# A change to a kernel

A Trainium2 kernel in raw Bass. Each change is traced through the code before it is run; then its result is given, and at the end why.

## The inputs

The reference program's inputs, by name, type and shape:

~~~text
L0_attn_x: float32 [16, 1024, 256]
L0_attn_W_ret: float32 [256, 256]
L0_attn_b_ret: float32 [256]
L0_attn_ln1_scale: float32 [256]
L0_attn_ln1_bias: float32 [256]
L0_attn_W1: float32 [256, 1024]
L0_attn_b1: float32 [1024]
L0_attn_W2: float32 [1024, 256]
L0_attn_b2: float32 [256]
L0_attn_ln2_scale: float32 [256]
L0_attn_ln2_bias: float32 [256]
L0_ffn_W_fc: float32 [1024, 256]
L0_ffn_ln_w: float32 [1024]
L0_ffn_ln_b: float32 [1024]
L0_ffn_W_proj: float32 [256, 1024]
~~~

## The kernel

This version passes the check below.

~~~python
from contextlib import ExitStack
import concourse.bass as bass
from concourse import mybir
F32 = mybir.dt.float32
F16 = mybir.dt.float16
U32 = mybir.dt.uint32
ALU = mybir.AluOpType
ACT = mybir.ActivationFunctionType
AX_X = mybir.AxisListType.X
P = 128
H = 256
F = 1024
KC = H // P
FC = F // P
TILES = 4
TOK = TILES * P
HALF = 512
NG = 4
LAG = 2
LAG2 = 3
EARLY1 = 1
EARLY = 2
SQ = 3
NORM_SCALE = 2.0 ** 10
PART_SCALE = 2.0 ** 14
GATE_SCALE = 2.0 ** 6
EPS = 1e-5
class Step:
    def __init__(self, pair, offset):
        self.pair, self.offset = pair, offset
    def shift(self, n):
        return Step(self.pair, self.offset + n)
    @property
    def parity(self):
        return self.offset % 2
    def value(self, per, n):
        return self.pair * (2 * per) + (self.offset * per + n)
def preln_retention_ffn_ternary_kernel(nc, x, W_ret, b_ret, ln1_scale, ln1_bias, W1, b1, W2, b2,
                                       ln2_scale, ln2_bias, W_fc, ln_w, ln_b, W_proj, out):
    B, S, _ = x.shape
    BLOCKS = B * S // TOK
    assert S == 2 * TOK and BLOCKS % 2 == 0
    x_flat = x.rearrange("b s d -> (b s) d")
    out_flat = out.rearrange("b s d -> (b s) d")
    with ExitStack() as ctx:
        def sb(name, shape, dt=F32):
            return ctx.enter_context(nc.sbuf_tensor(name, shape, dt))
        def sem(name):
            return ctx.enter_context(nc.semaphore(name))
        wret_hi, wret_lo = sb("wret_hi", [P, KC, H], F16), sb("wret_lo", [P, KC, H], F16)
        w1_hi, w1_lo = sb("w1_hi", [P, KC, F], F16), sb("w1_lo", [P, KC, F], F16)
        w2_hi, w2_lo = sb("w2_hi", [P, FC, H], F16), sb("w2_lo", [P, FC, H], F16)
        qfc = sb("qfc", [P, KC, F], F16)
        qproj = sb("qproj", [P, FC, H], F16)
        wret_raw, w1_raw = sb("wret_raw", [P, KC, H]), sb("w1_raw", [P, KC, F])
        wfc_raw, wproj_raw = sb("wfc_raw", [P, FC, H]), sb("wproj_raw", [P, KC, F])
        bret_col, s1_col, bias1_col = sb("bret_col", [P, KC]), sb("s1_col", [P, KC]), sb("bias1_col", [P, KC])
        b1_col, lnw_col, lnb_col = sb("b1_col", [P, FC]), sb("lnw_col", [P, FC]), sb("lnb_col", [P, FC])
        s1_row, hbias_row, b2_row = sb("s1_row", [P, H]), sb("hbias_row", [P, H]), sb("b2_row", [P, H])
        s2_row, bias2_row = sb("s2_row", [P, H]), sb("bias2_row", [P, H])
        cs_row, bp_row = sb("cs_row", [P, H]), sb("bp_row", [P, H])
        gate_col = sb("gate_col", [P, FC])
        ident, ones = sb("ident", [P, P]), sb("ones", [P, P])
        halves = sb("halves", [P, TOK])
        expo = sb("expo", [P, TILES])
        abs_sum = sb("abs_sum", [P, 2])
        thr, nthr = sb("thr", [P, 2]), sb("nthr", [P, 2])
        peak, peak_all = sb("peak", [P, 5]), sb("peak_all", [P, 5])
        pow2, ipow2 = sb("pow2", [P, 5]), sb("ipow2", [P, 5])
        part_inv = sb("part_inv", [P, 5])
        w1_peak, w1_inv = sb("w1_peak", [P, KC]), sb("w1_inv", [P, KC])
        ret_scale, w1_scale, w2_scale, gate_back = (sb(n, [P, 1]) for n in
                                                    ("ret_scale", "w1_scale", "w2_scale", "gate_back"))
        x_in, x_bias = sb("x_in", [P, 2, TILES, H]), sb("x_bias", [P, 2, TILES, H])
        x0, hs, xhat = sb("x0", [P, TILES, H]), sb("hs", [P, TILES, H]), sb("xhat", [P, TILES, H])
        h_res = sb("h_res", [P, 2, TILES, H])
        z = sb("z", [P, TILES, H])
        x1, x2 = sb("x1", [P, 2, TILES, H]), sb("x2", [P, TILES, H])
        g2 = sb("g2", [P, FC, TOK])
        square = sb("square", [P, SQ, TOK])
        g_sum = sb("g_sum", [P, 2, TOK])
        y = sb("y", [P, 2, TILES, H])
        x0T_hi, x0T_lo = sb("x0T_hi", [P, KC, TOK], F16), sb("x0T_lo", [P, KC, TOK], F16)
        xhT_hi, xhT_lo = sb("xhT_hi", [P, KC, TOK], F16), sb("xhT_lo", [P, KC, TOK], F16)
        x2T_hi, x2T_lo = sb("x2T_hi", [P, KC, TOK], F16), sb("x2T_lo", [P, KC, TOK], F16)
        tanh, ret = sb("tanh", [P, KC, TOK]), sb("ret", [P, 2, KC, TOK])
        g1T_hi, g1T_lo = sb("g1T_hi", [P, FC, TOK], F16), sb("g1T_lo", [P, FC, TOK], F16)
        g2T_hi, g2T_lo = sb("g2T_hi", [P, FC, TOK], F16), sb("g2T_lo", [P, FC, TOK], F16)
        def over(buffer, pattern, **sizes):
            return buffer[:].rearrange(pattern, **sizes)
        scratch = [g2[:, 4 * n:4 * n + 4].rearrange("p c n -> p (c n)") for n in range(2)]
        qproj_f = over(y, "p s t n -> p (s t) n")
        w2_raw = over(x1, "p s t n -> p (s t) n")
        lhs_bc = [buffer[:].bitcast(F32).rearrange("p c (e n) -> p (c e) n", n=P)[:, 0:FC] for buffer in (g2T_hi, g2T_lo)]
        LN = ("x", "h", "z", "1")
        bn = {n: sb(f"bn_{n}", [P, TILES, 6]) for n in LN}
        mv = {n: sb(f"mv_{n}", [P, TILES, 2]) for n in LN}
        neg_mean = {n: sb(f"neg_mean_{n}", [P, TILES]) for n in LN}
        var_eps = {n: sb(f"var_eps_{n}", [P, TILES]) for n in LN + ("g",)}
        rstd = {n: sb(f"rstd_{n}", [P, TILES]) for n in LN + ("g",)}
        g_back = sb("g_back", [P, TILES])
        neg_mean_g, mean_sq, mean2 = (sb(n, [P, TILES]) for n in ("neg_mean_g", "mean_sq", "mean2"))
        acc = [ctx.enter_context(nc.psum_tensor(f"acc{j}", [P, 2, H], F32)) for j in range(2)]
        ring = [ctx.enter_context(nc.psum_tensor(f"ring{j}", [P, HALF], F32)) for j in range(NG)]
        front = [ctx.enter_context(nc.psum_tensor(f"front{j}", [P, HALF], F32)) for j in range(2)]
        w_loaded, q_loaded, v_loaded = sem("w_loaded"), sem("q_loaded"), sem("v_loaded")
        pool_setup, dve_setup, act_setup, pe_setup = (sem(n) for n in
                                                      ("pool_setup", "dve_setup", "act_setup", "pe_setup"))
        x_loaded, y_stored = [sem("x_loaded0"), sem("x_loaded1")], [sem("y_stored0"), sem("y_stored1")]
        bn_done = {n: sem(f"bn_done_{n}") for n in LN}
        mv_done = {n: sem(f"mv_done_{n}") for n in LN}
        st_ready = {n: sem(f"st_ready_{n}") for n in LN + ("g",)}
        rs_done = {n: sem(f"rs_done_{n}") for n in LN + ("g",)}
        x0_ready, xbias_ready = sem("x0_ready"), sem("xbias_ready")
        x0_transposed, x0_hi, x0_lo = sem("x0_transposed"), sem("x0_hi"), sem("x0_lo")
        gates_ready, tanh_ready, scan_ready = sem("gates_ready"), sem("tanh_ready"), sem("scan_ready")
        ret_back, hs_ready = sem("ret_back"), sem("hs_ready")
        xhat_ready, hmul_done, hres_ready = sem("xhat_ready"), sem("hmul_done"), sem("hres_ready")
        xh_transposed, xh_hi, xh_lo = sem("xh_transposed"), sem("xh_hi"), sem("xh_lo")
        up1, gelu1, g1_hi, g1_lo = sem("up1"), sem("gelu1"), sem("g1_hi"), sem("g1_lo")
        down1, z_ready = sem("down1"), sem("z_ready")
        zn_done, zmul_done, x1_ready = sem("zn_done"), sem("zmul_done"), sem("x1_ready")
        x2_ready, x1b_ready, gback_ready = sem("x2_ready"), sem("x1b_ready"), sem("gback_ready")
        x2_transposed, x2_hi, x2_lo = sem("x2_transposed"), sem("x2_hi"), sem("x2_lo")
        up2, gelu2 = sem("up2"), sem("gelu2")
        g2_hi, g2_lo, squared = sem("g2_hi"), sem("g2_lo"), sem("squared")
        g_added, sq_added = sem("g_added"), sem("sq_added")
        g_totals, g_means, g_diff = sem("g_totals"), sem("g_means"), sem("g_diff")
        down2, centred, y_ready = sem("down2"), sem("centred"), sem("y_ready")
        block = ctx.enter_context(nc.Block())
        def steps(engine, step, first, between=None):
            for k in range(-2, first):
                if k == 1 and between:
                    between()
                step(Step(0, k))
            last = BLOCKS - 2
            with engine.Fori(0, (last - first) // 2) as pair:
                step(Step(pair, first), middle=True)
                step(Step(pair, first + 1), middle=True)
            for k in range(last, BLOCKS + 2):
                step(Step(0, k))
        def wait_alone(engine, past, past_value, semaphore, value):
            if not isinstance(value, int):
                engine.compute_val(value)
            engine.wait_ge(past, past_value)
            engine.wait_ge(semaphore, value)
        def runs(k, middle, shift):
            return middle or 0 <= k.offset + shift < BLOCKS
        def add_chunk(engine, b, n, c, src, slots, done, added):
            engine.wait_ge(done, b.value(FC, c + 1))
            if c > 1:
                engine.wait_ge(added, b.value(FC - 1, c - 1))
            engine.tensor_tensor(g_sum[:, n], src[:, 0] if c == 1 else g_sum[:, n], src[:, c % slots], ALU.add)\
                .then_inc(added, 1)
        def half_pairs(b):
            return b.pair + b.offset // 2
        @block.sync
        def _(sp):
            def load(k):
                sp.dma_start(x_in[:, k.parity], x_flat[bass.ts(k.value(1, 0), TOK), :]
                             .rearrange("(t p) d -> p t d", p=P)).then_inc(x_loaded[k.parity], 16)
            load(Step(0, 0))
            for dst, src in ((w1_raw, W1), (w2_raw, W2), (wret_raw, W_ret)):
                sp.dma_start(dst[:], src.rearrange("(c p) d -> p c d", p=P)).then_inc(w_loaded, 16)
            load(Step(0, 1))
            for dst, src in ((wfc_raw, W_fc), (wproj_raw, W_proj)):
                sp.dma_start(dst[:], src.rearrange("(c p) d -> p c d", p=P)).then_inc(q_loaded, 16)
            def step(k, middle=False):
                if runs(k, middle, 3) and runs(k, middle, 1):
                    sp.wait_ge(xbias_ready, k.shift(1).value(1, 1))
                    load(k.shift(3))
                if runs(k, middle, -2):
                    b = k.shift(-2)
                    sp.wait_ge(y_ready, b.value(1, 1))
                    sp.dma_start(out_flat[bass.ts(b.value(1, 0), TOK), :].rearrange("(t p) d -> p t d", p=P),
                                 y[:, b.parity]).then_inc(y_stored[b.parity], 16)
            for k in range(-1, 3):
                step(Step(0, k))
            with sp.Fori(0, (BLOCKS - 3 - 3) // 2) as pair:
                step(Step(pair, 3), middle=True)
                step(Step(pair, 4), middle=True)
            for k in range(BLOCKS - 3, BLOCKS + 2):
                step(Step(0, k))
            for s in y_stored:
                sp.wait_ge(s, 16 * BLOCKS // 2)
        @block.gpsimd
        def _(pool):
            pool.memset(ident[:], 0.0).then_inc(pool_setup, 1)
            pool.memset(ones[:], 1.0).then_inc(pool_setup, 1)
            pool.memset(halves[:], 0.5).then_inc(pool_setup, 1)
            pool.memset(expo[:], -0.5).then_inc(pool_setup, 1)
            pool.wait_ge(pool_setup, 4)
            pool.affine_select(out=ident[:], in_=ident[:], compare_op=ALU.not_equal, fill=1.0,
                               base=0, pattern=[[-1, P]], channel_multiplier=1).then_inc(pool_setup, 1)
            pool.wait_ge(dve_setup, PEAKS)
            pool.partition_all_reduce(peak_all[:], peak[:], P, bass.bass_isa.ReduceOp.max)\
                .then_inc(pool_setup, 1)
            pool.wait_ge(dve_setup, SCALES)
            def inverse_root(n, b):
                pool.wait_ge(st_ready[n], b.value(1, 1))
                pool.tensor_tensor(rstd[n][:], var_eps[n][:], expo[:], ALU.pow).then_inc(rs_done[n], 1)
                wait_alone(pool, pool_setup, 6, rs_done[n], b.value(1, 1))
            def normalise(dst, src, n, done):
                for t in range(TILES):
                    last = pool.tensor_scalar(dst[:, t], src[:, t], neg_mean[n][:, t:t + 1],
                                              rstd[n][:, t:t + 1], ALU.add, ALU.mult)
                last.then_inc(done, 1)
            def over_tiles(row):
                return row[:, None, :].to_broadcast([P, TILES, H])
            def step(k, middle=False):
                if runs(k, middle, -2):
                    b = k.shift(-2)
                    inverse_root("g", b)
                    pool.tensor_scalar(g_back[:], rstd["g"][:], gate_back[:, 0:1], None, ALU.mult)\
                        .then_inc(gback_ready, 1)
                if runs(k, middle, -1):
                    b = k.shift(-1)
                    inverse_root("1", b)
                    normalise(x2, x1[:, b.parity], "1", x2_ready)
                    pool.wait_ge(x2_ready, b.value(1, 1))
                    if not middle and b.offset == 0:
                        pool.wait_ge(dve_setup, SETUP_END)
                    pool.tensor_tensor(x1[:, b.parity], x1[:, b.parity], over_tiles(bp_row), ALU.add)\
                        .then_inc(x1b_ready, 1)
                if runs(k, middle, 1):
                    b = k.shift(1)
                    if not middle and b.offset == 0:
                        pool.wait_ge(x_loaded[0], 16)
                    pool.tensor_tensor(x_bias[:, b.parity], x_in[:, b.parity], over_tiles(bias2_row), ALU.add)\
                        .then_inc(xbias_ready, 1)
                    inverse_root("h", b)
                    normalise(xhat, hs, "h", xhat_ready)
                    pool.wait_ge(xhat_ready, b.value(1, 1))
                    pool.tensor_tensor(h_res[:, b.parity], xhat[:], over_tiles(s1_row), ALU.mult)\
                        .then_inc(hmul_done, 1)
                    pool.wait_ge(hmul_done, b.value(1, 1))
                    pool.tensor_tensor(h_res[:, b.parity], h_res[:, b.parity], over_tiles(hbias_row), ALU.add)\
                        .then_inc(hres_ready, 1)
                if runs(k, middle, 2):
                    b = k.shift(2)
                    inverse_root("x", b)
                    normalise(x0, x_in[:, b.parity], "x", x0_ready)
                if runs(k, middle, -1):
                    for c in range(1, FC):
                        add_chunk(pool, k.shift(-1), 1, c, square, SQ, squared, sq_added)
                if runs(k, middle, 0):
                    inverse_root("z", k)
                    normalise(x1[:, k.parity], z, "z", zn_done)
                    pool.wait_ge(zn_done, k.value(1, 1))
                    pool.tensor_tensor(x1[:, k.parity], x1[:, k.parity], over_tiles(s2_row), ALU.mult)\
                        .then_inc(zmul_done, 1)
                    pool.wait_ge(zmul_done, k.value(1, 1))
                    pool.tensor_tensor(x1[:, k.parity], x1[:, k.parity], x_bias[:, k.parity], ALU.add)\
                        .then_inc(x1_ready, 1)
            steps(pool, step, 2)
        @block.scalar
        def _(act):
            cols = ((s1_col, ln1_scale), (bias1_col, ln1_bias), (b1_col, b1), (lnw_col, ln_w), (lnb_col, ln_b),
                    (bret_col, b_ret))
            rows = ((s1_row, ln1_scale), (hbias_row, ln1_bias), (b2_row, b2), (s2_row, ln2_scale),
                    (bias2_row, ln2_bias))
            for dst, src in cols:
                with nc.allow_non_contiguous_dma("a few hundred elements, once"):
                    act.dma_start(dst[:], src.rearrange("(c p) -> p c", p=P)).then_inc(v_loaded, 16)
            for dst, src in rows:
                act.dma_start(dst[:], src.partition_broadcast(P)).then_inc(v_loaded, 16)
            act.wait_ge(w_loaded, 16 * 3)
            act.wait_ge(dve_setup, SCALES)
            act.activation(wret_hi[:], wret_raw[:], ACT.Copy, scale=part_inv[:, 0:1]).then_inc(act_setup, 1)
            for kc in range(KC):
                act.activation(w1_hi[:, kc], w1_raw[:, kc], ACT.Copy, scale=w1_inv[:, kc:kc + 1])\
                    .then_inc(act_setup, 1)
            act.activation(w2_hi[:], w2_raw, ACT.Copy, scale=part_inv[:, 2:3]).then_inc(act_setup, 1)
            act.wait_ge(q_loaded, 16 * 2)
            for n, raw in enumerate((wfc_raw, wproj_raw)):
                act.activation(scratch[n], raw[:].rearrange("p c d -> p (c d)"), ACT.Abs,
                               accum_out=abs_sum[:, n:n + 1]).then_inc(act_setup, 1)
            def high_parts(b, dst, transposed, done):
                for m in range(KC):
                    act.wait_ge(transposed, b.value(KC, m + 1))
                    act.activation(dst[:, m], front[m][:], ACT.Copy).then_inc(done, 1)
            def gelu_second(b, c):
                act.wait_ge(up2, b.value(FC, c + 1))
                act.activation(g2[:, c], ring[c % NG][:], ACT.Gelu, scale=1.0 / NORM_SCALE).then_inc(gelu2, 1)
            def gelu_and_high(k, c):
                g = ring[c % NG]
                act.wait_ge(up1, k.value(FC, c + 1))
                act.activation(g[:], g[:], ACT.Gelu_apprx_tanh, bias=b1_col[:, c:c + 1],
                               scale=w1_scale[:, 0:1]).then_inc(gelu1, 1)
                act.wait_ge(gelu1, k.value(FC, c + 1))
                act.activation(g1T_hi[:, c], g[:], ACT.Copy, scale=part_inv[:, 4:5]).then_inc(g1_hi, 1)
            def step(k, middle=False):
                for c in range(FC):
                    if runs(k, middle, 0):
                        gelu_and_high(k, c)
                    if c == X0T_AT and runs(k, middle, 1):
                        high_parts(k.shift(1), x0T_hi, x0_transposed, x0_hi)
                    if c == GATES_AT and runs(k, middle, 1):
                        for m in range(KC):
                            act.wait_ge(gates_ready, k.shift(1).value(KC, m + 1))
                            act.activation(tanh[:, m], front[m][:], ACT.Tanh, bias=bret_col[:, m:m + 1],
                                           scale=ret_scale[:, 0:1]).then_inc(tanh_ready, 1)
                    if c == X2T_AT and runs(k, middle, -1):
                        high_parts(k.shift(-1), x2T_hi, x2_transposed, x2_hi)
                if runs(k, middle, -1):
                    gelu_second(k.shift(-1), 0)
                for c in range(FC):
                    if runs(k, middle, -1):
                        b = k.shift(-1)
                        if c + 1 < FC:
                            gelu_second(b, c + 1)
                        act.wait_ge(gelu2, b.value(FC, c + 1))
                        act.activation(g2T_hi[:, c], g2[:, c], ACT.Copy, scale=gate_col[:, c:c + 1])\
                            .then_inc(g2_hi, 1)
                        if c >= SQ:
                            act.wait_ge(sq_added, b.value(FC - 1, max(c - SQ, 1)))
                        act.activation(square[:, c % SQ], g2[:, c], ACT.Square).then_inc(squared, 1)
                    if c == XHAT_AT and runs(k, middle, 1):
                        high_parts(k.shift(1), xhT_hi, xh_transposed, xh_hi)
            steps(act, step, 2)
        @block.vector
        def _(dve):
            count = [0]
            def link(instruction):
                count[0] += 1
                instruction.then_inc(dve_setup, 1)
                dve.wait_ge(dve_setup, count[0])
            def largest(n, src):
                link(dve.tensor_reduce(out=peak[:, n:n + 1], in_=src, axis=AX_X, op=ALU.max,
                                       apply_absolute_value=True))
            dve.wait_ge(v_loaded, 16 * 11)
            dve.wait_ge(w_loaded, 16 * 3)
            link(dve.tensor_reduce(out=w1_peak[:], in_=w1_raw[:], axis=AX_X, op=ALU.max,
                                   apply_absolute_value=True))
            link(dve.tensor_tensor(w1_peak[:], w1_peak[:], s1_col[:], ALU.mult))
            dve.wait_ge(pe_setup, PE_BIAS)
            link(dve.tensor_tensor(b1_col[:], front[0][:, 0:FC], b1_col[:], ALU.add))
            for n, src in enumerate((wret_raw[:].rearrange("p c n -> p (c n)"), w1_peak[:],
                                     w2_raw.rearrange("p c n -> p (c n)"), lnw_col[:], b1_col[:])):
                largest(n, src)
            assert count[0] == PEAKS
            dve.wait_ge(pool_setup, 6)
            link(dve.scalar_tensor_tensor(peak_all[:, 4:5], peak_all[:, 1:2], float(H), peak_all[:, 4:5],
                                          ALU.mult, ALU.add))
            link(dve.tensor_scalar(peak_all[:], peak_all[:], 2.0 ** -60, None, ALU.max))
            link(dve.tensor_single_scalar(pow2[:].bitcast(U32), peak_all[:].bitcast(U32), 0x7F800000,
                                          ALU.bitwise_and))
            link(dve.reciprocal(ipow2[:], pow2[:]))
            link(dve.tensor_scalar(part_inv[:], ipow2[:], PART_SCALE, None, ALU.mult))
            link(dve.tensor_scalar(w1_inv[:], s1_col[:], part_inv[:, 1:2], None, ALU.mult))
            link(dve.tensor_scalar(ret_scale[:], pow2[:, 0:1], 0.5 / (NORM_SCALE * PART_SCALE), None, ALU.mult))
            link(dve.tensor_scalar(w1_scale[:], pow2[:, 1:2], 1.0 / (NORM_SCALE * PART_SCALE), None, ALU.mult))
            link(dve.tensor_scalar(w2_scale[:], pow2[:, 2:3], pow2[:, 4:5], None, ALU.mult))
            link(dve.tensor_scalar(w2_scale[:], w2_scale[:], PART_SCALE ** -2, None, ALU.mult))
            link(dve.tensor_scalar(gate_back[:], pow2[:, 3:4], 1.0 / GATE_SCALE, None, ALU.mult))
            link(dve.tensor_scalar(gate_col[:], lnw_col[:], ipow2[:, 3:4], GATE_SCALE, ALU.mult, ALU.mult))
            link(dve.tensor_scalar(bret_col[:], bret_col[:], 0.5, None, ALU.mult))
            link(dve.tensor_scalar(s1_row[:], s1_row[:], 1.0 / NORM_SCALE, None, ALU.mult))
            link(dve.tensor_tensor(hbias_row[:], hbias_row[:], b2_row[:], ALU.add))
            assert count[0] == SCALES
            dve.wait_ge(act_setup, 1)
            link(dve.scalar_tensor_tensor(wret_lo[:], wret_raw[:], part_inv[:, 0:1], wret_hi[:],
                                          ALU.mult, ALU.subtract))
            for kc in range(KC):
                dve.wait_ge(act_setup, 2 + kc)
                link(dve.scalar_tensor_tensor(w1_lo[:, kc], w1_raw[:, kc], w1_inv[:, kc:kc + 1], w1_hi[:, kc],
                                              ALU.mult, ALU.subtract))
            dve.wait_ge(act_setup, 2 + KC)
            link(dve.scalar_tensor_tensor(w2_lo[:], w2_raw, part_inv[:, 2:3], w2_hi[:], ALU.mult, ALU.subtract))
            assert count[0] == PARTS
            def ternary():
                dve.wait_ge(pe_setup, PE_SUMS)
                link(dve.tensor_scalar(thr[:], ring[0][:, 0:2], 0.5 / (H * F), 0.5e-6, ALU.mult, ALU.add))
                link(dve.tensor_scalar(nthr[:], thr[:], -1.0, None, ALU.mult))
                for n, raw in enumerate((wfc_raw, wproj_raw)):
                    flat = raw[:].rearrange("p c d -> p (c d)")
                    link(dve.tensor_scalar(scratch[n], flat, nthr[:, n:n + 1], None, ALU.is_lt))
                    link(dve.scalar_tensor_tensor(flat, flat, thr[:, n:n + 1], scratch[n],
                                                  ALU.is_gt, ALU.subtract))
                assert count[0] == TERNARY
                for c in range(FC):
                    link(dve.tensor_scalar(lhs_bc[0][:, c], ones[:], gate_col[:, c:c + 1], None, ALU.mult))
                    link(dve.tensor_scalar(lhs_bc[1][:, c], ones[:], lnb_col[:, c:c + 1], None, ALU.mult))
                assert count[0] == TERNARY + 2 * FC
            def ternary_back():
                for n in range(4):
                    dve.wait_ge(pe_setup, PE_SUMS + n + 1)
                    kc, c0 = n // 2, 4 * (n % 2)
                    link(dve.tensor_copy(qfc[:, kc, c0 * P:(c0 + 4) * P], ring[n][:]))
                for n in range(4):
                    dve.wait_ge(pe_setup, PE_SUMS + 4 + n + 1)
                    link(dve.tensor_copy(qproj[:, 2 * n:2 * n + 2].rearrange("p c d -> p (c d)"), ring[n][:]))
                    link(dve.tensor_copy(qproj_f[:, 2 * n:2 * n + 2].rearrange("p c d -> p (c d)"), ring[n][:]))
                assert count[0] == BACK
                dve.wait_ge(pe_setup, PE_ROWS)
                link(dve.tensor_copy(cs_row[:], acc[0][:, 0]))
                link(dve.tensor_copy(bp_row[:], acc[1][:, 0]))
                assert count[0] == SETUP_END
            def statistics(n, b, src, var_scale, eps):
                for t in range(TILES):
                    last = dve.bn_stats(bn[n][:, t], src[:, t])
                last.then_inc(bn_done[n], 1)
                wait_alone(dve, dve_setup, PARTS, bn_done[n], b.value(1, 1))
                for t in range(TILES):
                    last = dve.bn_aggr(mv[n][:, t], bn[n][:, t])
                last.then_inc(mv_done[n], 1)
                dve.wait_ge(mv_done[n], b.value(1, 1))
                dve.tensor_scalar(neg_mean[n][:], mv[n][:, :, 0], -1.0, None, ALU.mult)
                dve.tensor_scalar(var_eps[n][:], mv[n][:, :, 1], var_scale, eps, ALU.mult, ALU.add)\
                    .then_inc(st_ready[n], 1)
            def low_parts(b, dst_hi, dst_lo, hi_done, lo_done):
                for m in range(KC):
                    dve.wait_ge(hi_done, b.value(KC, m + 1))
                    dve.tensor_tensor(dst_lo[:, m], front[m][:], dst_hi[:, m], ALU.subtract).then_inc(lo_done, 1)
            def finish(b, middle):
                dve.wait_ge(g_totals, b.value(1, 1))
                dve.tensor_scalar(neg_mean_g[:], front[0][:, 0:TILES], -1.0 / F, None, ALU.mult).then_inc(g_means, 1)
                dve.tensor_scalar(mean_sq[:], front[0][:, TILES:2 * TILES], 1.0 / F, EPS, ALU.mult, ALU.add)\
                    .then_inc(g_means, 1)
                dve.wait_ge(g_means, b.value(3, 1))
                dve.tensor_tensor(mean2[:], neg_mean_g[:], neg_mean_g[:], ALU.mult).then_inc(g_means, 1)
                dve.wait_ge(g_means, b.value(3, 3))
                dve.tensor_tensor(mean2[:], mean_sq[:], mean2[:], ALU.subtract).then_inc(g_diff, 1)
                dve.wait_ge(g_diff, b.value(1, 1))
                dve.tensor_scalar(var_eps["g"][:], mean2[:], EPS, None, ALU.max).then_inc(st_ready["g"], 1)
                if middle or b.offset >= 2:
                    dve.wait_ge(y_stored[b.parity], half_pairs(b) * 16)
                dve.wait_ge(down2, b.value(1, 1))
                for t in range(TILES):
                    last = dve.scalar_tensor_tensor(y[:, b.parity, t], cs_row[:], neg_mean_g[:, t:t + 1],
                                                    acc[t // 2][:, t % 2], ALU.mult, ALU.add)
                last.then_inc(centred, 1)
            def finish_out(b):
                dve.wait_ge(gback_ready, b.value(1, 1))
                dve.wait_ge(x1b_ready, b.value(1, 1))
                dve.wait_ge(centred, b.value(1, 1))
                for t in range(TILES):
                    last = dve.scalar_tensor_tensor(y[:, b.parity, t], y[:, b.parity, t], g_back[:, t:t + 1],
                                                    x1[:, b.parity, t], ALU.mult, ALU.add)
                last.then_inc(y_ready, 1)
            def step(k, middle=False):
                if runs(k, middle, -2):
                    finish(k.shift(-2), middle)
                for c in range(FC):
                    if runs(k, middle, 0):
                        dve.wait_ge(g1_hi, k.value(FC, c + 1))
                        dve.scalar_tensor_tensor(g1T_lo[:, c], ring[c % NG][:], part_inv[:, 4:5], g1T_hi[:, c],
                                                 ALU.mult, ALU.subtract).then_inc(g1_lo, 1)
                    if c == FINISH_AT and runs(k, middle, -2):
                        finish_out(k.shift(-2))
                    if c == X0T_AT and runs(k, middle, 1):
                        low_parts(k.shift(1), x0T_hi, x0T_lo, x0_hi, x0_lo)
                    if c == GATES_AT and runs(k, middle, 1):
                        b = k.shift(1)
                        for m in range(KC):
                            dve.wait_ge(tanh_ready, b.value(KC, m + 1))
                            first = b.parity == 0
                            dve.tensor_tensor_scan(ret[:, b.parity, m], halves[:], tanh[:, m],
                                                   -2.0 if first else ret[:, 0, m, TOK - 1:TOK],
                                                   ALU.mult, ALU.add).then_inc(scan_ready, 1)
                    if c == STAT1_AT and runs(k, middle, -1):
                        b = k.shift(-1)
                        dve.wait_ge(x1_ready, b.value(1, 1))
                        statistics("1", b, x1[:, b.parity], NORM_SCALE ** -2, EPS * NORM_SCALE ** -2)
                    if c == RET_AT and runs(k, middle, 1):
                        b = k.shift(1)
                        for j in range(2):
                            dve.wait_ge(ret_back, b.value(2, j + 1))
                            dve.scalar_tensor_tensor(hs[:, 2 * j:2 * j + 2].rearrange("p t d -> p (t d)"),
                                                     front[j][:], NORM_SCALE / 4,
                                                     x0[:, 2 * j:2 * j + 2].rearrange("p t d -> p (t d)"),
                                                     ALU.mult, ALU.add).then_inc(hs_ready, 1)
                        dve.wait_ge(hs_ready, b.value(2, 2))
                        statistics("h", b, hs, NORM_SCALE ** -2, EPS)
                    if c == X2T_AT and runs(k, middle, -1):
                        low_parts(k.shift(-1), x2T_hi, x2T_lo, x2_hi, x2_lo)
                    if c == STATX_AT and runs(k, middle, 2):
                        b = k.shift(2)
                        dve.wait_ge(x_loaded[b.parity], half_pairs(b) * 16 + 16)
                        statistics("x", b, x_in[:, b.parity], NORM_SCALE ** -2, EPS * NORM_SCALE ** -2)
                if runs(k, middle, 0):
                    dve.wait_ge(down1, k.value(1, 1))
                    dve.wait_ge(hres_ready, k.value(1, 1))
                    for j in range(2):
                        dve.scalar_tensor_tensor(z[:, 2 * j:2 * j + 2], acc[j][:], w2_scale[:, 0:1],
                                                 h_res[:, k.parity, 2 * j:2 * j + 2], ALU.mult, ALU.add)\
                            .then_inc(z_ready, 1)
                for c in range(FC):
                    if runs(k, middle, -1):
                        b = k.shift(-1)
                        if c > 0:
                            add_chunk(dve, b, 0, c, g2, FC, gelu2, g_added)
                        dve.wait_ge(g2_hi, b.value(FC, c + 1))
                        dve.scalar_tensor_tensor(g2T_lo[:, c], g2[:, c], gate_col[:, c:c + 1],
                                                 g2T_hi[:, c], ALU.mult, ALU.subtract).then_inc(g2_lo, 1)
                    if c == XHAT_AT and runs(k, middle, 1):
                        low_parts(k.shift(1), xhT_hi, xhT_lo, xh_hi, xh_lo)
                    if c == STATZ_AT and runs(k, middle, 0):
                        dve.wait_ge(z_ready, k.value(2, 2))
                        statistics("z", k, z, 1.0, EPS)
                if not middle and k.offset == -1:
                    ternary()
            steps(dve, step, 4, ternary_back)
        @block.tensor
        def _(pe):
            def transposes(src, done):
                for m in range(KC):
                    for t in range(TILES):
                        last = pe.transpose(front[m][:, t * P:(t + 1) * P], src[:, t, m * P:(m + 1) * P], ident[:])
                    last.then_inc(done, 1)
            pe.wait_ge(w_loaded, 16 * 3)
            pe.wait_ge(v_loaded, 16 * 11)
            pe.wait_ge(pool_setup, 5)
            for c in range(FC):
                for kc in range(KC):
                    last = pe.matmul(front[0][:, c:c + 1], w1_raw[:, kc, c * P:(c + 1) * P], bias1_col[:, kc:kc + 1],
                                     start=(kc == 0), stop=(kc == KC - 1))
            last.then_inc(pe_setup, 1)
            pe.wait_ge(act_setup, 2 + KC + 2)
            pe.matmul(ring[0][:, 0:2], ones[:], abs_sum[:], start=True, stop=True).then_inc(pe_setup, 1)
            pe.wait_ge(dve_setup, PARTS)
            def ternary():
                pe.wait_ge(dve_setup, TERNARY)
                for kc in range(KC):
                    for c0 in (0, 4):
                        for c in range(c0, c0 + 4):
                            last = pe.transpose(ring[2 * kc + c0 // 4][:, (c - c0) * P:(c - c0 + 1) * P],
                                                wfc_raw[:, c, kc * P:(kc + 1) * P], ident[:])
                        last.then_inc(pe_setup, 1)
                for n in range(4):
                    pe.wait_ge(dve_setup, TERNARY + 2 * FC + n + 1)
                    for c in (2 * n, 2 * n + 1):
                        for kc in range(KC):
                            last = pe.transpose(ring[n][:, ((c % 2) * KC + kc) * P:((c % 2) * KC + kc + 1) * P],
                                                wproj_raw[:, kc, c * P:(c + 1) * P], ident[:])
                    last.then_inc(pe_setup, 1)
                pe.wait_ge(dve_setup, BACK)
                pe.wait_ge(z_ready, 2)
                for n in range(2):
                    for c in range(FC):
                        last = pe.matmul(acc[n][:, 0], lhs_bc[n][:, c], qproj_f[:, c],
                                         start=(c == 0), stop=(c == FC - 1))
                last.then_inc(pe_setup, 1)
                pe.wait_ge(dve_setup, SETUP_END)
            def products(dst, parts, first=True, last=True, **kw):
                for n, (lhsT, rhs) in enumerate(parts):
                    mm = pe.matmul(dst, lhsT, rhs, start=first and n == 0, stop=last and n == len(parts) - 1, **kw)
                return mm
            def up_first(k, c):
                cols = slice(c * P, (c + 1) * P)
                products(ring[c % NG][:], [
                    p for kc in range(KC) for p in ((w1_hi[:, kc, cols], xhT_hi[:, kc]),
                                                    (w1_hi[:, kc, cols], xhT_lo[:, kc]),
                                                    (w1_lo[:, kc, cols], xhT_hi[:, kc]))]).then_inc(up1, 1)
            def down_first(k, c):
                pe.wait_ge(g1_lo, k.value(FC, c + 1))
                for t in range(TILES):
                    cols = slice(t * P, (t + 1) * P)
                    mm = products(acc[t // 2][:, t % 2], ((g1T_hi[:, c, cols], w2_hi[:, c]),
                                                          (g1T_hi[:, c, cols], w2_lo[:, c]),
                                                          (g1T_lo[:, c, cols], w2_hi[:, c])),
                                  first=c == 0 and t % 2 == 0, last=c == FC - 1, skip_group_check=True)
                if c == FC - 1:
                    mm.then_inc(down1, 1)
            def up_second(b, c):
                if c >= NG:
                    pe.wait_ge(gelu2, b.value(FC, c - NG + 1))
                products(ring[c % NG][:], [
                    (qfc[:, kc, c * P:(c + 1) * P], part[:, kc])
                    for kc in range(KC) for part in (x2T_hi, x2T_lo)]).then_inc(up2, 1)
            def totals(b):
                pe.wait_ge(g_added, b.value(FC - 1, FC - 1))
                pe.wait_ge(sq_added, b.value(FC - 1, FC - 1))
                for n in range(2):
                    for t in range(TILES):
                        last = pe.matmul(front[0][:, n * TILES + t:n * TILES + t + 1], g_sum[:, n, t * P:(t + 1) * P],
                                         ones[:, 0:1], start=n == 0 and t == 0, stop=True, skip_group_check=True)
                last.then_inc(g_totals, 1)
            def down_second(b, c):
                pe.wait_ge(g2_lo, b.value(FC, c + 1))
                for t in range(TILES):
                    cols = slice(t * P, (t + 1) * P)
                    mm = products(acc[t // 2][:, t % 2], ((g2T_hi[:, c, cols], qproj[:, c]),
                                                          (g2T_lo[:, c, cols], qproj[:, c])),
                                  first=c == 0 and t % 2 == 0, last=c == FC - 1, skip_group_check=True)
                if c == FC - 1:
                    mm.then_inc(down2, 1)
            def starts_early(k, middle):
                return middle or k.offset > 1
            def step(k, middle=False):
                if runs(k, middle, 0) and not starts_early(k, middle):
                    pe.wait_ge(xh_lo, k.value(KC, KC))
                if not middle and k.offset == 0:
                    pe.wait_ge(dve_setup, PARTS + 1)
                for c in range(FC + LAG):
                    if c < FC and runs(k, middle, 0) and not (c < EARLY1 and starts_early(k, middle)):
                        up_first(k, c)
                    if c >= LAG and runs(k, middle, 0):
                        if c == LAG and (middle or k.offset >= 2):
                            pe.wait_ge(centred, k.shift(-2).value(1, 1))
                        down_first(k, c - LAG)
                    if c == TOTALS_AT and runs(k, middle, -2):
                        totals(k.shift(-2))
                    if c == X0T_AT and runs(k, middle, 1):
                        if runs(k, middle, -2):
                            pe.wait_ge(g_means, k.shift(-2).value(3, 2))
                        pe.wait_ge(x0_ready, k.shift(1).value(1, 1))
                        transposes(x0, x0_transposed)
                    if c == GATES_AT and runs(k, middle, 1):
                        pe.wait_ge(x0_lo, k.shift(1).value(KC, KC))
                        for m in range(KC):
                            cols = slice(m * P, (m + 1) * P)
                            products(front[m][:], [
                                p for kc in range(KC) for p in ((wret_hi[:, kc, cols], x0T_hi[:, kc]),
                                                                (wret_hi[:, kc, cols], x0T_lo[:, kc]),
                                                                (wret_lo[:, kc, cols], x0T_hi[:, kc]))])\
                                .then_inc(gates_ready, 1)
                    if c == RET_AT and runs(k, middle, 1):
                        b = k.shift(1)
                        pe.wait_ge(scan_ready, b.value(KC, KC))
                        for t in range(TILES):
                            for m in range(KC):
                                mm = pe.transpose(front[t // 2][:, (t % 2) * H + m * P:(t % 2) * H + (m + 1) * P],
                                                  ret[:, b.parity, m, t * P:(t + 1) * P], ident[:])
                            if t % 2:
                                mm.then_inc(ret_back, 1)
                    if c == X2T_AT and runs(k, middle, -1):
                        if runs(k, middle, 1):
                            pe.wait_ge(hs_ready, k.shift(1).value(2, 2))
                        pe.wait_ge(x2_ready, k.shift(-1).value(1, 1))
                        transposes(x2, x2_transposed)
                    ahead = c - (FC + LAG - 1 - EARLY)
                    if 0 <= ahead < EARLY and runs(k, middle, -1):
                        if ahead == 0:
                            pe.wait_ge(x2_lo, k.shift(-1).value(KC, KC))
                        up_second(k.shift(-1), ahead)
                for c in range(EARLY, FC + LAG2):
                    if runs(k, middle, -1):
                        if c < FC:
                            up_second(k.shift(-1), c)
                        if c >= LAG2:
                            if c == LAG2 and runs(k, middle, 0):
                                pe.wait_ge(z_ready, k.value(2, 2))
                            ahead = c - (FC + LAG2 - 1 - EARLY1)
                            if 0 <= ahead < EARLY1 and runs(k, middle, 1) and starts_early(k.shift(1), middle):
                                if ahead == 0:
                                    pe.wait_ge(xh_lo, k.shift(1).value(KC, KC))
                                up_first(k.shift(1), ahead)
                            down_second(k.shift(-1), c - LAG2)
                    if c == XHAT_AT and runs(k, middle, 1):
                        pe.wait_ge(xhat_ready, k.shift(1).value(1, 1))
                        transposes(xhat, xh_transposed)
            steps(pe, step, 2, ternary)
X0T_AT, GATES_AT, STAT1_AT, RET_AT, X2T_AT = 1,3,2,5,6
TOTALS_AT = 1
FINISH_AT, STATX_AT = 3,4
XHAT_AT, STATZ_AT = 2,7
PEAKS = 3 + 5
SCALES = PEAKS + 15
PARTS = SCALES + 2 + KC
TERNARY = PARTS + 6
BACK = TERNARY + 2 * FC + 4 + 8
SETUP_END = BACK + 2
PE_BIAS = 1
PE_SUMS = 2
PE_ROWS = PE_SUMS + 8 + 1
_INS = ["L0_attn_x", "L0_attn_W_ret", "L0_attn_b_ret", "L0_attn_ln1_scale", "L0_attn_ln1_bias", "L0_attn_W1",
        "L0_attn_b1", "L0_attn_W2", "L0_attn_b2", "L0_attn_ln2_scale", "L0_attn_ln2_bias", "L0_ffn_W_fc",
        "L0_ffn_ln_w", "L0_ffn_ln_b", "L0_ffn_W_proj"]
_OUTS = [((16, 1024, 256), "float32")]
def kernel(**inputs):
    import numpy as _np
    import concourse.bacc as _bacc
    from concourse import mybir as _mybir
    from concourse.bass_utils import run_bass_kernel_spmd as _run
    nc = _bacc.Bacc("TRN2", target_bir_lowering=False, num_devices=1)
    arrays, args = {}, []
    for name in _INS:
        a = _np.ascontiguousarray(inputs[name])
        arrays[f"in_{name}_dram"] = a
        args.append(nc.dram_tensor(f"in_{name}_dram", a.shape, _mybir.dt.from_np(a.dtype), kind="ExternalInput").ap())
    for i, (shape, dtype) in enumerate(_OUTS):
        dt = _mybir.dt.from_np(_np.dtype(dtype))
        args.append(nc.dram_tensor(f"out_{i}_dram", shape, dt, kind="ExternalOutput").ap())
    preln_retention_ffn_ternary_kernel(nc, *args)
    r = _run(nc, [arrays], core_ids=[0])
    got = tuple(r.results[0][f"out_{i}_dram"] for i in range(len(_OUTS)))
    return got[0]
~~~

## The check

Each version is built for the chip and then run in the instruction-level simulator with its race detector on. The run must end, and the outputs must be finite and agree with the reference within bounds. A version can fail by a data race, a semaphore race, a deadlock, NaN or inf, wrong values, a read of memory that it has not written, or a refusal by the build. The simulator fills memory that was never written with NaN and refuses most reads of bytes that still belong to an earlier tile.

## Change 1, to the kernel above

~~~diff
--- before.py
+++ after.py
@@ -413,23 +413,25 @@
                     dve.wait_ge(hi_done, b.value(KC, m + 1))
                     dve.tensor_tensor(dst_lo[:, m], front[m][:], dst_hi[:, m], ALU.subtract).then_inc(lo_done, 1)
             def finish(b, middle):
-                dve.wait_ge(g_totals, b.value(1, 1))
+                dve.wait_ge(g_totals, b.value(2, 1))
                 dve.tensor_scalar(neg_mean_g[:], front[0][:, 0:TILES], -1.0 / F, None, ALU.mult).then_inc(g_means, 1)
-                dve.tensor_scalar(mean_sq[:], front[0][:, TILES:2 * TILES], 1.0 / F, EPS, ALU.mult, ALU.add)\
+                dve.wait_ge(g_means, b.value(3, 1))
+                if middle or b.offset >= 2:
+                    dve.wait_ge(y_stored[b.parity], half_pairs(b) * 16)
+                dve.wait_ge(down2, b.value(1, 1))
+                for t in range(TILES):
+                    last = dve.scalar_tensor_tensor(y[:, b.parity, t], cs_row[:], neg_mean_g[:, t:t + 1],
+                                                    acc[t // 2][:, t % 2], ALU.mult, ALU.add)
+                last.then_inc(centred, 1)
+            def variance_g(b):
+                dve.wait_ge(g_totals, b.value(2, 2))
+                dve.tensor_scalar(mean_sq[:], front[1][:, 0:TILES], 1.0 / F, EPS, ALU.mult, ALU.add)\
                     .then_inc(g_means, 1)
-                dve.wait_ge(g_means, b.value(3, 1))
                 dve.tensor_tensor(mean2[:], neg_mean_g[:], neg_mean_g[:], ALU.mult).then_inc(g_means, 1)
                 dve.wait_ge(g_means, b.value(3, 3))
                 dve.tensor_tensor(mean2[:], mean_sq[:], mean2[:], ALU.subtract).then_inc(g_diff, 1)
                 dve.wait_ge(g_diff, b.value(1, 1))
                 dve.tensor_scalar(var_eps["g"][:], mean2[:], EPS, None, ALU.max).then_inc(st_ready["g"], 1)
-                if middle or b.offset >= 2:
-                    dve.wait_ge(y_stored[b.parity], half_pairs(b) * 16)
-                dve.wait_ge(down2, b.value(1, 1))
-                for t in range(TILES):
-                    last = dve.scalar_tensor_tensor(y[:, b.parity, t], cs_row[:], neg_mean_g[:, t:t + 1],
-                                                    acc[t // 2][:, t % 2], ALU.mult, ALU.add)
-                last.then_inc(centred, 1)
             def finish_out(b):
                 dve.wait_ge(gback_ready, b.value(1, 1))
                 dve.wait_ge(x1b_ready, b.value(1, 1))
@@ -446,6 +448,8 @@
                         dve.wait_ge(g1_hi, k.value(FC, c + 1))
                         dve.scalar_tensor_tensor(g1T_lo[:, c], ring[c % NG][:], part_inv[:, 4:5], g1T_hi[:, c],
                                                  ALU.mult, ALU.subtract).then_inc(g1_lo, 1)
+                    if c == TOTALS_AT[1] - 1 and runs(k, middle, -2):
+                        variance_g(k.shift(-2))
                     if c == FINISH_AT and runs(k, middle, -2):
                         finish_out(k.shift(-2))
                     if c == X0T_AT and runs(k, middle, 1):
@@ -503,8 +507,10 @@
             steps(dve, step, 4, ternary_back)
         @block.tensor
         def _(pe):
-            def transposes(src, done):
+            def transposes(src, done, totals_of=None):
                 for m in range(KC):
+                    if totals_of:
+                        pe.wait_ge(g_means, totals_of.value(3, m + 1))
                     for t in range(TILES):
                         last = pe.transpose(front[m][:, t * P:(t + 1) * P], src[:, t, m * P:(m + 1) * P], ident[:])
                     last.then_inc(done, 1)
@@ -568,13 +574,11 @@
                 products(ring[c % NG][:], [
                     (qfc[:, kc, c * P:(c + 1) * P], part[:, kc])
                     for kc in range(KC) for part in (x2T_hi, x2T_lo)]).then_inc(up2, 1)
-            def totals(b):
-                pe.wait_ge(g_added, b.value(FC - 1, FC - 1))
-                pe.wait_ge(sq_added, b.value(FC - 1, FC - 1))
-                for n in range(2):
-                    for t in range(TILES):
-                        last = pe.matmul(front[0][:, n * TILES + t:n * TILES + t + 1], g_sum[:, n, t * P:(t + 1) * P],
-                                         ones[:, 0:1], start=n == 0 and t == 0, stop=True, skip_group_check=True)
+            def totals(b, n):
+                pe.wait_ge((g_added, sq_added)[n], b.value(FC - 1, FC - 1))
+                for t in range(TILES):
+                    last = pe.matmul(front[n][:, t:t + 1], g_sum[:, n, t * P:(t + 1) * P],
+                                     ones[:, 0:1], start=t == 0, stop=True, skip_group_check=True)
                 last.then_inc(g_totals, 1)
             def down_second(b, c):
                 pe.wait_ge(g2_lo, b.value(FC, c + 1))
@@ -599,13 +603,11 @@
                         if c == LAG and (middle or k.offset >= 2):
                             pe.wait_ge(centred, k.shift(-2).value(1, 1))
                         down_first(k, c - LAG)
-                    if c == TOTALS_AT and runs(k, middle, -2):
-                        totals(k.shift(-2))
+                    if c in TOTALS_AT and runs(k, middle, -2):
+                        totals(k.shift(-2), TOTALS_AT.index(c))
                     if c == X0T_AT and runs(k, middle, 1):
-                        if runs(k, middle, -2):
-                            pe.wait_ge(g_means, k.shift(-2).value(3, 2))
                         pe.wait_ge(x0_ready, k.shift(1).value(1, 1))
-                        transposes(x0, x0_transposed)
+                        transposes(x0, x0_transposed, k.shift(-2) if runs(k, middle, -2) else None)
                     if c == GATES_AT and runs(k, middle, 1):
                         pe.wait_ge(x0_lo, k.shift(1).value(KC, KC))
                         for m in range(KC):
@@ -651,8 +653,8 @@
                         pe.wait_ge(xhat_ready, k.shift(1).value(1, 1))
                         transposes(xhat, xh_transposed)
             steps(pe, step, 2, ternary)
-X0T_AT, GATES_AT, STAT1_AT, RET_AT, X2T_AT = 1,3,2,5,6
-TOTALS_AT = 1
+X0T_AT, GATES_AT, STAT1_AT, RET_AT, X2T_AT = 2,4,2,6,7
+TOTALS_AT = (0, 1)
 FINISH_AT, STATX_AT = 3,4
 XHAT_AT, STATZ_AT = 2,7
 PEAKS = 3 + 5
~~~

### Trace

1. The hunks, in order.
- `finish`: waits `g_totals` at `b.value(2, 1)`, writes `neg_mean_g` from `front[0]`, then does the centring of `y`. The variance lines move into `variance_g`, which reads `front[1][:, 0:TILES]` after `g_totals` `b.value(2, 2)`.
- Vector `step`: calls `variance_g` at `c == TOTALS_AT[1] - 1`, that is c = 0.
- `transposes`: optional `totals_of`, a `g_means` wait per m.
- `totals(b, n)`: one half per call, into `front[n][:, 0:4]`, with one `g_totals` increment each.
- PE `step`: halves at c = 0 and c = 1; the single `g_means` wait before the x0 transposes goes.
- Constants: X0T 1→2, GATES 3→4, RET 5→6, X2T 6→7; STAT1 stays 2.

2. Semaphore counts. `value(per, n)` is block·per + n. `g_totals` now gets two increments per block: block 0 waits for 1 and 2, block 1 for 3 and 4, block 31 for 63 and 64. In Vector's loop, `Step(pair, 4)` shifted by -2 gives 4·pair + 5 and 4·pair + 6, which agrees. `g_means` still gets three: `neg_mean_g`, `mean_sq`, the square. The order of these on the Vector engine is unchanged, so 3b+1 still means `neg_mean_g` and 3b+2 still means `mean_sq`. All increments of each semaphore come from one engine. The Trainium skill gives Vector a strict FIFO queue and says matmuls complete in program order.

3. Is `front` free when the halves are written at c = 0 and 1 of step k? The previous users are the xhat transposes of block k, in step k-1. PE waits `xh_lo` at `k.shift(1).value(KC, KC)` before the early `up_first` at c = 9 of that step's second loop. `low_parts` increments `xh_lo` for both m, each after the ScalarE read through `xh_hi`. Totals first run at k = 2, and `starts_early` holds for offset 2, so step 1 made that wait. For k = 32 and 33 there is no such transpose. The last users are then x2 transposes (step 31 for block 30, step 32 for block 31), covered by the `x2_lo` wait before `up_second`. Both banks are free at c = 0.

4. Accumulation bits. `start=t == 0` clears the bits of the bank of `front[n]`; columns 1 to 3 come without start and find their bits clear, so they overwrite. Each half now has its own start in its own bank. Vector's read of `front[0]` during the second half therefore touches a different bank from PE's write: eight one-bank tensors (2 acc, 4 ring, 2 front) fill PSUM. No collision.

5. Can the x0 transposes overwrite totals too early? m = 0 writes `front[0]` after `g_means` 3b+1, the completion of its only reader. m = 1 writes `front[1]` after 3b+2, the completion of `mean_sq`. A `Step` defines neither `__bool__` nor `__len__`, so block 0 is truthy and the wait is not skipped. In steps 31 and 32 the x0 transposes do not run; x2 transposes are the next writers. They wait `x2_ready` of k-1, which Pool reaches only after `inverse_root("g", b)`, whose `st_ready["g"]` follows both reads. Closed there as well.

6. Data inside Vector. `neg_mean_g` is waited for by `dve.wait_ge(g_means, b.value(3, 1))` before the centring, and that wait also precedes the square in `variance_g`. The subtraction waits 3b+3. The next block overwrites `neg_mean_g` after the square was waited for at 3b+3 and the centring at `centred` in `finish_out`. `var_eps["g"]` is rewritten after `gback_ready` of the previous block, which `finish_out` waited for. `acc` is still protected by `centred` before `down_first` at c = 2.

7. `g_sum`. Half 0 is rewritten by Vector in step k's second loop, after `finish` saw 2b+1. Half 1 is rewritten by Pool in step k, after `st_ready["g"]`, which follows 2b+2. The waits `g_added` and `sq_added` are split by half, each for the half it reads. Closed.

8. Is there a cycle around c = 0 and 1? Vector at the head of step k waits for 2b+1 (PE c = 0) and `down2` (PE step k-1). It does g1_lo of chunk 0, then waits for 2b+2, which PE issues at c = 1. Between, PE does only `up_first(k, 1)` and the `sq_added` wait, met by Pool in step k-1 from ScalarE squares of step k-1. PE's first dependence on step k's Vector work is at c = 2 (`centred`, `g1_lo` 1), both issued before `variance_g`. The x0 transposes at c = 2 need 3b+2, produced at Vector c = 0. No cycle.

9. Shifted stages. x0 at c = 2: PE issues `up_first(2)` first, so ScalarE reaches its c = 2 copy; Vector subtracts at c = 2. Gates at c = 4: `x0_lo` comes from Vector c = 2, tanh and scan follow at c = 4. Ret at c = 6: `scan_ready` comes from c = 4, and the scan is after the tanh that read `front`. Vector then makes `hs` and its statistics at c = 6, which release Pool's xhat for the second loop.

10. X2T at 7 now shares its iteration with `ahead == 0` (FC + LAG - 1 - EARLY = 7). Does the `x2_lo` wait come before its producer? The transposes stand above it in the body. They need `hs_ready` (Vector c = 6) and `x2_ready`, which follows STAT1 at Vector c = 2 and Pool's g step. ScalarE reaches c = 7 after `up_first(7)`, issued earlier in PE's same iteration; Vector's g1_lo of chunk 7 then precedes `low_parts`. Everything needed is already issued. ScalarE and Vector loops run to c = 7, so no stage is dropped. `up_second(0)` writes ring[0] at c = 7; its reader, chunk 4, was waited for by `down_first(4)` at c = 6. Chunk 5 and ring[1] are covered at c = 7 for `up_second(1)` at c = 8.

11. Pool and first trips. `finish_out` at c = 3 needs `gback_ready`, at the head of Pool's step k, and `variance_g` precedes it at c = 0. x2 still precedes Pool's h stage, so Vector at c = 6 holds nothing that Pool's x2 needs. At k = -1 and 0 `totals_of` is None and no totals were written; at k = 1 block -1 does not run. The setup's use of `front[0]` for `b1_col` ends before `PARTS`, for which PE waits.

12. Weighing. No fault was met. The riskiest new access is PE's totals and then transposes through `front[1]`; `pe.wait_ge(g_means, totals_of.value(3, m + 1))` closes it, with `xh_lo` before it. The arithmetic is unchanged and operand shapes stay [P, 4] and [P, 1]. The forecast is a pass.

Verdict before the run: it passes the check (chance of passing: 90 in 100).

### Result

The version passed the check.

## Why change 1 passed

A near version failed with a data race:

~~~text
PsumBankConflict: PSUM bank conflict (core 0): DVE READ(front1) and the earlier PE WRITE(front1) both use PSUM bank 7, partitions 0-31, and nothing orders them: the earlier instruction is PE instruction #585 and engine DVE is only synchronized with PE instructions through #575.
Prior Instruction I-3488 :  PE Matmult out=[dt.float32@front1_set+7:[[512, 128], [1, 1]]] in=[dt.float32@ones_set:[[128, 128], [1, 1]], dt.float32@g_sum_set+896:[[1024, 128], [1, 128]]] start_tensor_calc=False stop_tensor_calc=True tile_size=(128, 128) tile_position=(0, 0)  update:S[g_totals]++1
[cut]
~~~

From that version to this one:

~~~diff
--- before.py
+++ after.py
@@ -415,5 +415,5 @@
             def finish(b, middle):
                 dve.wait_ge(g_totals, b.value(2, 1))
-                dve.tensor_scalar(neg_mean_g[:], front[1][:, 0:TILES], -1.0 / F, None, ALU.mult).then_inc(g_means, 1)
+                dve.tensor_scalar(neg_mean_g[:], front[0][:, 0:TILES], -1.0 / F, None, ALU.mult).then_inc(g_means, 1)
                 dve.wait_ge(g_means, b.value(3, 1))
                 if middle or b.offset >= 2:
@@ -426,5 +426,5 @@
             def variance_g(b):
                 dve.wait_ge(g_totals, b.value(2, 2))
-                dve.tensor_scalar(mean_sq[:], front[1][:, TILES:2 * TILES], 1.0 / F, EPS, ALU.mult, ALU.add)\
+                dve.tensor_scalar(mean_sq[:], front[1][:, 0:TILES], 1.0 / F, EPS, ALU.mult, ALU.add)\
                     .then_inc(g_means, 1)
                 dve.tensor_tensor(mean2[:], neg_mean_g[:], neg_mean_g[:], ALU.mult).then_inc(g_means, 1)
@@ -510,6 +510,6 @@
             def transposes(src, done, totals_of=None):
                 for m in range(KC):
-                    if m == 1 and totals_of:
-                        pe.wait_ge(g_means, totals_of.value(3, 2))
+                    if totals_of:
+                        pe.wait_ge(g_means, totals_of.value(3, m + 1))
                     for t in range(TILES):
                         last = pe.transpose(front[m][:, t * P:(t + 1) * P], src[:, t, m * P:(m + 1) * P], ident[:])
@@ -578,6 +578,6 @@
                 pe.wait_ge((g_added, sq_added)[n], b.value(FC - 1, FC - 1))
                 for t in range(TILES):
-                    last = pe.matmul(front[1][:, n * TILES + t:n * TILES + t + 1], g_sum[:, n, t * P:(t + 1) * P],
-                                     ones[:, 0:1], start=n == 0 and t == 0, stop=True, skip_group_check=True)
+                    last = pe.matmul(front[n][:, t:t + 1], g_sum[:, n, t * P:(t + 1) * P],
+                                     ones[:, 0:1], start=t == 0, stop=True, skip_group_check=True)
                 last.then_inc(g_totals, 1)
             def down_second(b, c):
~~~

The fragile place is the first half's read. `finish` now waits only for `g_totals` at `b.value(2, 1)`, and after that half PE goes on to `up_first(k, 1)` and the second half with no wait for Vector's read. What keeps this right is `front[n][:, t:t + 1]` in `totals`, with `neg_mean_g` read from `front[0]` and `mean_sq` from `front[1]`: the early read and the later write lie in different banks.

The near version wrote both halves to `front[1]`. Its message names the write at `front1_set+7`, column 4 + 3, the last matmul of the second half, PE #585. Synchronisation reached #575. The ten instructions #576 to #585 match the six products of `up_first(k, 1)` and the four second-half matmuls, so the unnamed DVE read is very likely the one into `neg_mean_g`. Its columns were disjoint from column 7. The rule, from the message and the Trainium skill's PSUM page, goes by bank and quadrant.

Using `front[0]` brings its own need: the m = 0 transposes overwrite it, and `pe.wait_ge(g_means, totals_of.value(3, m + 1))` holds them for its reader. The kernel before the change was protected by one `g_totals` increment after all eight matmuls.

The trace in hindsight. The forecast was right. Step 4 decided it: the read of `front[0]` and the second half's write use different banks, which is exactly what the near version lacked. Step 5 closes the other new need, with 3b+1 before `front[0]` is overwritten and 3b+2 before `front[1]` is. Recounted: 2b+1 and 2b+2 for `g_totals`, 63 and 64 for block 31, and `ahead == 0` at c = 7 all agree with the code. The pass settles, for the simulator, the doubts about the cycle in step 8 and the shifted stages in steps 9 and 10. Chip behaviour was not run.

To carry over. When one completion signal over several matmul outputs is split so that a reader starts after the first part, check that the later part writes another PSUM bank or quadrant, or waits for that read; disjoint columns of one bank and quadrant are not enough.
